# A change to a kernel

A Trainium2 kernel in Tile for eight cores. Each change is traced through the code before it is run; then its result is given, and at the end why.

## The inputs

From the reference program:

~~~python
kernel_name = 'mk_decoder_preln_d1_seqx_r4_75b89a'
~~~

The reference program's inputs, by name, type and shape, before any split over the cores:

~~~text
x: bfloat16 [4, 512, 512]
ctx_1024: bfloat16 [4, 512, 256]
L0_attn_Wq: bfloat16 [512, 2048]
L0_attn_Wk: bfloat16 [512, 128]
L0_attn_Wv: bfloat16 [512, 128]
L0_attn_Wo: bfloat16 [2048, 512]
L0_xattn_in_proj_w: bfloat16 [512, 256]
L0_xattn_conv_w: bfloat16 [512, 1, 4]
L0_xattn_conv_b: bfloat16 [512]
L0_xattn_x_proj_w: bfloat16 [48, 512]
L0_xattn_dt_proj_w: bfloat16 [512, 16]
L0_xattn_dt_proj_b: bfloat16 [512]
L0_xattn_A_log: bfloat16 [512, 16]
L0_xattn_D: bfloat16 [512]
L0_ffn_gate_w: bfloat16 [32, 512]
L0_ffn_gate_bias: bfloat16 [32]
L0_ffn_fc1_w: bfloat16 [256, 512]
L0_ffn_fc2_w: bfloat16 [512, 256]
L0_ffn_w1: bfloat16 [32, 256, 256]
L0_ffn_w2: bfloat16 [32, 256, 256]
L0_ffn_shared_up_w: bfloat16 [1024, 512]
L0_ffn_shared_down_w: bfloat16 [512, 1024]
~~~

## The kernel

This version passes the check below.

~~~python
from contextlib import ExitStack
import numpy as np
import ml_dtypes
import concourse.bass as bass
from concourse import mybir
from concourse.libnrt import get_dma_mask_from_physical, logical_to_physical_core_id
F32 = mybir.dt.float32
BF = mybir.dt.bfloat16
F16 = mybir.dt.float16
AF = mybir.ActivationFunctionType
ALU = mybir.AluOpType
PSUM = bass.MemoryType.PSUM
POOL = mybir.EngineType.Pool
PAIR = ("core_a", "core_b")
ALL = ("core_a", "core_b", "hbm")
SCALE = float(1.0 / np.sqrt(128.0))
def input_shard_spec():
    return {
        "x": (PAIR, None, None),
        "ctx_1024": (PAIR, None, None),
        "L0_ffn_w1": (ALL, None, None),
        "L0_ffn_w2": (ALL, None, None),
        "L0_ffn_shared_up_w": (ALL, None),
        "L0_ffn_shared_down_w": (None, ALL),
    }
def _route(arm, peer):
    src = arm.logical
    dst = src - src % 8 + peer
    ps = logical_to_physical_core_id(src)
    pd = logical_to_physical_core_id(dst)
    return pd % 8, arm.pa.rid, get_dma_mask_from_physical(ps, pd)
def _consts():
    eye = np.eye(128, dtype=np.float32)
    mk = np.zeros((2, 128, 2, 128), np.float32)
    mk[0, :, 0] = eye
    mk[1, :, 1] = eye
    ic = np.zeros((128, 160), np.float32)
    ic[:, 0:128] = eye
    for n in range(32):
        ic[16 + n, 128 + n] = 1
        ic[80 + n, 128 + n] = 1
    return mk, ic
def _sz(dt):
    return 4 if dt == F32 else 2
def kernel(tc, ins, outs):
    nc = tc.nc
    out = outs[0]
    x = ins["x"]
    ctx = ins["ctx_1024"]
    W = {k.split("_", 2)[2] if k.startswith("L0_") else k: v for k, v in ins.items()}
    bf = ml_dtypes.bfloat16
    mk_np, ic_np = _consts()
    hS = nc.sync.partition_id() % 2
    own = bass.ds(hS, 1)
    hV = nc.vector.partition_id() % 2
    ownV = bass.ds(hV, 1)
    with ExitStack() as st:
        P = st.enter_context(tc.tile_pool(name="P", bufs=1))
        PS = st.enter_context(tc.tile_pool(name="PS", bufs=1, space=PSUM))
        DR = st.enter_context(tc.tile_pool(name="DR", bufs=1, space=bass.MemoryType.DRAM))
        nm = [0]
        def T(shape, dt, name, off, bufs=1):
            return P.tile(shape, dt, name=name, tag=name, bufs=bufs, offset=off)
        class Region:
            def __init__(self, base, size):
                self.p, self.end = base, base + size
            def __call__(self, shape, dt, name, bufs=1):
                n = _sz(dt) * int(np.prod(shape[1:]))
                n = (n + 31) // 32 * 32
                off = self.p
                self.p += n * bufs
                assert self.p <= self.end, (name, self.p, self.end)
                if bufs > 1:
                    return lambda: T(shape, dt, name, off, bufs)
                return T(shape, dt, name, off)
        def ps(tag, bufs, shape=(128, 512), dt=F32):
            nm[0] += 1
            return PS.tile(list(shape), dt, name=f"{tag}{nm[0]}", tag=tag, bufs=bufs)
        K = 1024
        base = [0]
        def region(size):
            size = int(size)
            r = base[0]
            base[0] += size
            return r, size
        cst = region(106.75 * K)
        rW, rA, rE, rM, rD, rX = (region(k * K) for k in (16, 16, 27, 10, 24, 8))
        C = Region(*cst)
        every = C([128, 8, 5120], BF, "every")
        gpar = C([128, 2, 2, 128], F32, "gpar")
        xdr = C([112, 512], F32, "xdr")
        gath = nc.dram_tensor("gath", [2, 8, 128, 512], BF).ap()
        cc = st.enter_context(
            tc.collective(
                replica_groups=[list(range(8))],
                shared_outs=[every[:], gpar[:], xdr[:], gath],
                sems=6,
            )
        )
        s_w, s_x, s_g, s_o = cc.sems[0], cc.sems[1], cc.sems[2:4], cc.sems[4:6]
        def cnt(src, dst):
            return bin(get_dma_mask_from_physical(
                logical_to_physical_core_id(src), logical_to_physical_core_id(dst)
            )).count("1")
        def pair_send(dst, srcs, sem):
            for arm in tc.SwitchCoreId([POOL], n=128):
                r = arm.logical % 8
                tp, rid, mask = _route(arm, r ^ 1)
                cc.remote_dma(
                    dst, srcs[r % 2], remote_sem=sem, pid=tp, routing_id=rid, dma_engine_mask=mask
                )
                cc.wait_inc(sem, cnt(arm.logical ^ 1, arm.logical), acquire=[dst], expected_ns=4000)
        A = Region(rD[0] + 4 * K, 28 * K)
        D = Region(*rD)
        xnT = D([128, 4, 512], F16, "xnT")
        E = Region(*rE)
        blk = "(j two p) {0} -> two p j {1}"
        inw = A([128, 2, 256], BF, "inw")
        ctx_sb = A([128, 4, 256], BF, "ctx_sb")
        idc = C([128, 160], BF, "idc")
        xs = C([128, 2, 2, 512], BF, "xs")
        cw = C([128, 2, 4], BF, "cw")
        cb = C([128, 2], BF, "cb")
        xpw = A([48, 2, 128], BF, "xpw")
        dtw = C([128, 2, 112], BF, "dtw")
        dtb = C([128, 2], BF, "dtb")
        dpar = C([128, 2], BF, "dpar")
        alog = C([128, 2, 16], BF, "alog")
        wk = A([128, 4, 128], BF, "wk")
        wv = A([128, 4, 128], BF, "wv")
        nc.vector.memset(dtw[:], 0.0)
        nc.sync.dma_start(out=inw[:], in_=W["in_proj_w"].rearrange("(j two p) d -> two p j d", two=2, p=128)[own])
        nc.scalar.dma_start(out=ctx_sb[:], in_=ctx[0].rearrange("(b p) m -> p b m", p=128))
        nc.scalar.dma_start(out=idc[:], in_=nc.inline_tensor(ic_np.astype(bf), name="c_id")[:, :])
        nc.sync.dma_start(out=cw[:], in_=W["conv_w"].rearrange("(j two p) o t -> two p j (o t)", two=2, p=128)[own])
        nc.sync.dma_start(out=cb[:], in_=W["conv_b"].rearrange("(j two p) -> two p j", two=2, p=128)[own])
        nc.sync.dma_start(out=xpw[:], in_=W["x_proj_w"].rearrange("r (j two p) -> two r j p", two=2, p=128)[own])
        xv = x[0].rearrange("(j two p) d -> p j two d", two=2, p=128)
        for j in range(2):
            nc.scalar.dma_start(out=xs[:, j], in_=xv[:, j])
        dv = W["dt_proj_w"].rearrange("(j two p) r -> two p j r", two=2, p=128)
        nc.sync.dma_start(out=dtw[:, :, 0:16], in_=dv[own])
        nc.sync.dma_start(out=dtb[:], in_=W["dt_proj_b"].rearrange("(j two p) -> two p j", two=2, p=128)[own])
        nc.sync.dma_start(out=alog[:], in_=W["A_log"].rearrange("(j two p) n -> two p j n", two=2, p=128)[own])
        nc.sync.dma_start(out=dpar[:], in_=W["D"].rearrange("(j two p) -> two p j", two=2, p=128)[own])
        nc.sync.dma_start(out=wk[:], in_=W["Wk"].rearrange("(k p) e -> p k e", p=128))
        nc.sync.dma_start(out=wv[:], in_=W["Wv"].rearrange("(k p) e -> p k e", p=128))
        w1n = E([128, 4, 2, 256], BF, "w1n")
        w2n = E([128, 4, 2, 256], BF, "w2n")
        upn = E([128, 4, 128], BF, "upn")
        dnn = E([128, 4, 128], BF, "dnn")
        fc1n = E([128, 2, 512], BF, "fc1n")
        fc2n = E([128, 4, 256], BF, "fc2n")
        gwn = E([32, 512], BF, "gwn")
        xn = E([128, 4, 512], F16, "xn")
        gb = C([128, 32], BF, "gb")
        mk = C([128, 2, 128], F32, "mk")
        nc.sync.dma_start(out=w1n[:], in_=W["w1"].rearrange("e (a p) l -> p e a l", p=128))
        nc.sync.dma_start(out=w2n[:], in_=W["w2"].rearrange("e (a p) l -> p e a l", p=128))
        nc.sync.dma_start(out=upn[:], in_=W["shared_up_w"].rearrange("p (k d) -> p k d", k=4))
        nc.sync.dma_start(out=dnn[:], in_=W["shared_down_w"].rearrange("(k p) i -> p k i", p=128))
        WQ = W["Wq"].rearrange("(k p) e -> p k e", p=128)
        def wload(name, slot, src):
            t = T([128, 4, 512], BF, name, slot)
            nc.sync.dma_start(out=t[:], in_=src)
            return t
        WO = W["Wo"].rearrange("(k p) e -> p k e", p=128)
        wqs = [wload("wq0", rW[0], WQ[:, :, 0:512])]
        nc.sync.dma_start(out=fc1n[:], in_=W["fc1_w"].rearrange("(a p) d -> p a d", p=128))
        nc.sync.dma_start(out=fc2n[:], in_=W["fc2_w"].rearrange("(a p) d -> p a d", p=128))
        nc.sync.dma_start(out=gwn[:], in_=W["gate_w"][:, :])
        nc.sync.dma_start(out=gb[:], in_=W["gate_bias"][:].unsqueeze(0).to_broadcast([128, 32]))
        nc.sync.dma_start(out=mk[:], in_=nc.inline_tensor(mk_np, name="c_mk")[own])
        for k in range(1, 4):
            wqs.append(wload(f"wq{k}", rW[0] + 4 * K * k, WQ[:, :, 512 * k : 512 * (k + 1)]))
        wos = [None, None] + [
            wload(f"wo{k}", rA[0] + (2 + (k - 2)) * 4 * K, WO[:, 4 * k : 4 * k + 4, :]) for k in (2, 3)
        ]
        idb = idc[:, 0:128]
        idh = C([128, 128], F16, "idh")
        nc.vector.tensor_copy(idh[:], idb)
        idf = C([128, 128], F32, "idf")
        nc.gpsimd.tensor_copy(idf[:], idb)
        cbf = C([128, 2], F32, "cbf")
        nc.vector.tensor_copy(cbf[:], cb[:])
        cwf = C([128, 2, 4], F32, "cwf")
        nc.vector.tensor_copy(cwf[:], cw[:])
        mhalf = C([128, 1], F32, "mhalf")
        nc.vector.memset(mhalf[:], -0.5)
        ctxT = A([128, 2, 512], BF, "ctxT")
        inT = A([128, 2, 256], BF, "inT")
        t = ps("m", 2, (128, 2, 512), BF)
        for m in range(2):
            for b in range(4):
                nc.tensor.transpose(
                    t[:, m, b * 128 : (b + 1) * 128], ctx_sb[:, b, m * 128 : (m + 1) * 128], idb
                )
        nc.scalar.copy(ctxT[:], t[:])
        t = ps("m", 2, (128, 2, 256), BF)
        for m in range(2):
            for b in range(2):
                nc.tensor.transpose(
                    t[:, m, b * 128 : (b + 1) * 128], inw[:, b, m * 128 : (m + 1) * 128], idb
                )
        nc.vector.tensor_copy(inT[:], t[:])
        diag = A([128, 8, 128], BF, "diag")
        for e in range(2):
            for k in range(4):
                nc.vector.tensor_scalar(
                    diag[:, e * 4 + k, :], idb, cwf[:, e, k : k + 1], None, ALU.mult
                )
        xpT = A([128, 2, 112], BF, "xpT")
        nc.gpsimd.memset(xpT[:], 0.0)
        t = ps("m", 2, (128, 2, 64), BF)
        for e in range(2):
            nc.tensor.transpose(t[:, e, 0:48], xpw[:, e, :], idb[0:48, 0:48])
        nc.vector.tensor_copy(xpT[:, :, 0:48], t[:, :, 0:48])
        nc.vector.tensor_copy(xpT[:, :, 64:112], t[:, :, 0:48])
        dtT = C([112, 2, 128], BF, "dtT")
        nc.vector.tensor_copy(dtw[:, :, 64:80], dtw[:, :, 0:16])
        t = ps("m", 2, (128, 2, 128), BF)
        for j in range(2):
            nc.tensor.transpose(t[0:112, j, :], dtw[:, j, :], idb)
        nc.vector.tensor_copy(dtT[:], t[0:112, :, :])
        u = C([128, 2, 512], F32, "u")
        xh = A([128, 2, 515], BF, "xh")
        xl = A([128, 2, 515], BF, "xl")
        nc.gpsimd.memset(xh[:, :, 0:3], 0.0)
        nc.gpsimd.memset(xl[:, :, 0:3], 0.0)
        uh = A([128, 2, 512], BF, "uh")
        ul = A([128, 2, 512], BF, "ul")
        for e in range(2):
            p = ps("m", 2)
            for k in range(2):
                nc.tensor.matmul(
                    p[:], lhsT=inT[:, k, e * 128 : (e + 1) * 128], rhs=ctxT[:, k, :],
                    start=(k == 0), stop=(k == 1),
                )
            nc.scalar.copy(xh[:, e, 3:515], p[:])
            nc.vector.tensor_tensor(xl[:, e, 3:515], p[:], xh[:, e, 3:515], ALU.subtract)
            q = ps("S", 2)
            i = 0
            for k in range(4):
                for s in (xh, xl):
                    nc.tensor.matmul(
                        q[:], lhsT=diag[:, e * 4 + k, :], rhs=s[:, e, k : k + 512],
                        start=(i == 0), stop=(i == 7),
                    )
                    i += 1
            nc.scalar.activation(u[:, e, :], q[:], AF.Silu, bias=cbf[:, e : e + 1])
            nc.vector.tensor_copy(uh[:, e, :], u[:, e, :])
            nc.vector.tensor_tensor(ul[:, e, :], u[:, e, :], uh[:, e, :], ALU.subtract)
        p = ps("m", 2)
        for e in range(2):
            for k, s in enumerate((uh, ul)):
                nc.tensor.matmul(
                    p[0:112, :], lhsT=xpT[:, e, :], rhs=s[:, e, :],
                    start=(e == 0 and k == 0), stop=(e == 1 and k == 1),
                )
        xdp = A([112, 512], F32, "xdp")
        nc.scalar.copy(xdp[:], p[0:112, :])
        pair_send(xdr[:], (xdp[:], xdp[:]), s_x)
        f_s6 = C([128, 6], F32, "s6", 4)
        f_mv = C([128, 2], F32, "mv", 4)
        f_rs = C([128, 1], F32, "rs", 4)
        def ln_stats(src):
            s6, mv, rs = f_s6(), f_mv(), f_rs()
            nc.vector.bn_stats(s6[:], src)
            nc.vector.bn_aggr(mv[:], s6[:])
            nc.vector.tensor_scalar(mv[:, 1:2], mv[:, 1:2], 1e-5, None, ALU.add)
            nc.gpsimd.tensor_tensor(rs[:], mv[:, 1:2], mhalf[:], ALU.pow)
            return mv, rs
        for b in range(4):
            mv, rs = ln_stats(xs[:, b // 2, b % 2, :])
            nc.vector.tensor_scalar(
                xn[:, b, :], xs[:, b // 2, b % 2, :], mv[:, 0:1], rs[:], ALU.subtract, ALU.mult
            )
            t = ps("m", 2, (128, 4, 128), F16)
            for k in range(4):
                nc.tensor.transpose(t[:, k, :], xn[:, b, k * 128 : (k + 1) * 128], idh[:])
            nc.scalar.copy(xnT[:, :, b * 128 : (b + 1) * 128], t[:])
        xqT = C([128, 4, 2, 128], F16, "xqT")
        for j in range(2):
            nc.vector.tensor_copy(
                xqT[:, :, j : j + 1, :],
                xnT[:].rearrange("p k (j two q) -> p k j two q", j=2, two=2)[:, :, j, ownV, :],
            )
        kT = C([128, 512], F16, "kT")
        p = ps("m", 2)
        for k in range(4):
            nc.tensor.matmul(p[:], lhsT=wk[:, k, :], rhs=xnT[:, k, :], start=(k == 0), stop=(k == 3))
        nc.scalar.copy(kT[:], p[:])
        va = C([128, 4, 129], F16, "va")
        nc.gpsimd.memset(va[:, :, 128:129], 1.0)
        p = ps("m", 2)
        for b in range(4):
            for k in range(4):
                nc.tensor.matmul(
                    p[:, b * 128 : (b + 1) * 128], lhsT=xnT[:, k, b * 128 : (b + 1) * 128],
                    rhs=wv[:, k, :], start=(k == 0), stop=(k == 3),
                )
        nc.vector.tensor_copy(va[:, :, 0:128], p[:].rearrange("p (b e) -> p b e", b=4))
        mine = T([128, 5120], BF, "mine", rM[0])
        for e in range(4):
            t = ps("m", 2, (128, 1024), BF)
            for kl in range(2):
                for a in range(2):
                    nc.tensor.transpose(
                        t[:, kl * 256 + a * 128 : kl * 256 + (a + 1) * 128],
                        w1n[:, e, a, kl * 128 : (kl + 1) * 128], idb,
                    )
                    nc.tensor.transpose(
                        t[:, 512 + kl * 256 + a * 128 : 512 + kl * 256 + (a + 1) * 128],
                        w2n[:, e, a, kl * 128 : (kl + 1) * 128], idb,
                    )
            (nc.vector.tensor_copy if e % 2 else nc.scalar.copy)(mine[:, e * 1024 : (e + 1) * 1024], t[:])
        t = ps("m", 2, (128, 1024), BF)
        for k in range(4):
            nc.tensor.transpose(t[:, k * 128 : (k + 1) * 128], upn[:, k, :], idb)
            nc.tensor.transpose(t[:, 512 + k * 128 : 512 + (k + 1) * 128], dnn[:, k, :], idb)
        nc.scalar.copy(mine[:, 4096:5120], t[:])
        inc_w = cc.remote_dma_broadcast_einops(
            every[:], mine[:], remote_sem=s_w, repeat="R p f -> S p R f"
        )
        fc1T = C([128, 4, 256], BF, "fc1T")
        fc2T = C([128, 2, 512], BF, "fc2T")
        gwT = C([128, 4, 32], BF, "gwT")
        t = ps("m", 2, (128, 4, 256), BF)
        for k in range(4):
            for a in range(2):
                nc.tensor.transpose(
                    t[:, k, a * 128 : (a + 1) * 128], fc1n[:, a, k * 128 : (k + 1) * 128], idb
                )
        nc.scalar.copy(fc1T[:], t[:])
        t = ps("m", 2, (128, 2, 512), BF)
        for k in range(2):
            for a in range(4):
                nc.tensor.transpose(
                    t[:, k, a * 128 : (a + 1) * 128], fc2n[:, a, k * 128 : (k + 1) * 128], idb
                )
        nc.vector.tensor_copy(fc2T[:], t[:])
        t = ps("m", 2, (128, 4, 32), BF)
        for k in range(4):
            nc.tensor.transpose(t[:, k, :], gwn[:, k * 128 : (k + 1) * 128], idb[0:32, 0:32])
        nc.scalar.copy(gwT[:], t[:])
        xd32 = A([112, 512], F32, "xd32")
        nc.vector.tensor_tensor(xd32[:], xdp[:], xdr[:], ALU.add)
        xd = C([112, 512], BF, "xd")
        nc.vector.tensor_copy(xd[:], xd32[:])
        nc.vector.tensor_tensor(xd[64:112, :], xd32[64:112, :], xd[64:112, :], ALU.subtract)
        dtbf = C([128, 2], F32, "dtbf")
        nc.vector.tensor_copy(dtbf[:], dtb[:])
        dpf = C([128, 2], F32, "dpf")
        nc.vector.tensor_copy(dpf[:], dpar[:])
        dt = T([128, 2, 512], F32, "dt", rX[0])
        dtu = T([128, 2, 512], F32, "dtu", rX[0] + 4 * K)
        for j in range(2):
            p = ps("m", 2)
            nc.tensor.matmul(p[:], lhsT=dtT[:, j, :], rhs=xd[:], start=True, stop=True)
            nc.scalar.activation(dt[:, j, :], p[:], AF.Softplus, bias=dtbf[:, j : j + 1])
            nc.vector.tensor_tensor(dtu[:, j, :], dt[:, j, :], u[:, j, :], ALU.mult)
        aexp = C([128, 2, 16], F32, "aexp")
        nc.scalar.activation(aexp[:], alog[:], AF.Exp)
        aneg = C([128, 2, 16], F32, "aneg")
        nc.vector.tensor_scalar(aneg[:], aexp[:], -1.0, None, ALU.mult)
        for k in range(2):
            wos[k] = wload(f"wo{k}", rW[0] + 4 * K * k, WO[:, 4 * k : 4 * k + 4, :])
        f_pT = D([128, 4, 512], F16, "pT", 2)
        f_qT = D([128, 2, 256], F16, "qT", 2)
        f_o16 = D([128, 2, 2, 128], F16, "o16", 2)
        f_rc = C([128, 2, 1], F32, "rc", 4)
        oTt = D([128, 16, 256], F16, "oT")
        H = [dict() for _ in range(8)]
        def at_q(hp):
            d = H[hp]
            d["q"] = f_qT()
            wq = wqs[hp // 2]
            p = ps("m", 2)
            for a in range(2):
                for k in range(4):
                    c = (hp % 2) * 256 + a * 128
                    nc.tensor.matmul(
                        p[:, a * 256 : (a + 1) * 256], lhsT=wq[:, k, c : c + 128],
                        rhs=xqT[:, k, :, :], start=(k == 0), stop=(k == 3),
                    )
            nc.scalar.copy(d["q"][:], p[:].rearrange("p (a q) -> p a q", a=2))
        def at_s(hp, t4):
            d = H[hp]
            if t4 == 0:
                d["p"] = f_pT()
            s = ps("S", 2)
            nc.tensor.matmul(
                s[:], lhsT=kT[:, t4 * 128 : (t4 + 1) * 128], rhs=d["q"][:], start=True, stop=True
            )
            nc.scalar.activation(d["p"][:, t4, :], s[:], AF.Exp, scale=SCALE)
        def at_av(hp):
            d = H[hp]
            d["av"] = []
            for qb in range(2):
                av = ps("m", 2, (128, 2, 129))
                for a in range(2):
                    for t4 in range(4):
                        c = a * 256 + qb * 128
                        nc.tensor.matmul(
                            av[:, a, :], lhsT=d["p"][:, t4, c : c + 128], rhs=va[:, t4, :],
                            start=(t4 == 0), stop=(t4 == 3),
                        )
                d["av"].append(av)
        def at_norm(hp):
            d = H[hp]
            d["o"] = f_o16()
            for qb in range(2):
                rc = f_rc()
                av = d["av"][qb]
                nc.vector.reciprocal(rc[:], av[:, :, 128:129])
                nc.vector.tensor_tensor(
                    d["o"][:, qb, :, :], av[:, :, 0:128], rc[:].to_broadcast([128, 2, 128]), ALU.mult
                )
        def at_t(hp):
            d = H[hp]
            t = ps("m", 2, (128, 4, 128), F16)
            for a in range(2):
                for qb in range(2):
                    nc.tensor.transpose(t[:, a * 2 + qb, :], d["o"][:, qb, a, :], idh[:])
            nc.scalar.copy(
                oTt[:, 2 * hp : 2 * hp + 2, :].rearrange("p a q -> p (a q)"),
                t[:].rearrange("p a q -> p (a q)"),
            )
        E2 = Region(*rE)
        f_da = E2([128, 2, 256], F32, "da", 4)
        f_ss = E2([128, 2, 256], F32, "ss", 7)
        f_bs = E2([128, 1, 256], F32, "bs", 3)
        f_yt = lambda: T([128, 2, 256], F32, "yt", rE[0] + 8 * K + 14 * K + 3 * K)
        carry = C([128, 16, 2], F32, "carry")
        U = [dict() for _ in range(32)]
        y = [None, None]
        def lsl(i):
            c = i // 16
            return slice(c * 256, (c + 1) * 256)
        def sc_bc(i):
            u_ = [(0, i), (1, i - 2)]
            u_ = [(k, m) for k, m in u_ if 0 <= m < 32]
            bc = ps("bc", 2, (128, 2, 256))
            for k, m in u_:
                col = 128 + 16 * k + m % 16
                nc.tensor.matmul(
                    bc[:, k, :], lhsT=idc[0:112, col : col + 1].to_broadcast([112, 128]),
                    rhs=xd[:, lsl(m)], start=True, stop=True,
                )
            if i < 32:
                bs = f_bs()
                nc.scalar.copy(bs[:, 0, :], bc[:, 0, :])
                U[i]["bs"] = bs
            if i >= 2:
                U[i - 2]["c"] = bc
        def sc_da(i):
            da = f_da()
            U[i]["da"] = da
            for j in range(2):
                nc.scalar.activation(
                    da[:, j, :], dt[:, j, lsl(i)], AF.Exp, scale=aneg[:, j, i % 16 : i % 16 + 1]
                )
        def sc_db(i):
            ss = f_ss()
            U[i]["s"] = ss
            nc.gpsimd.tensor_tensor(
                ss[:], dtu[:, :, lsl(i)], U[i]["bs"][:].to_broadcast([128, 2, 256]), ALU.mult
            )
        def sc_scan(i):
            ss, da = U[i]["s"], U[i]["da"]
            for j in range(2):
                nc.vector.tensor_tensor_scan(
                    ss[:, j, :], da[:, j, :], ss[:, j, :],
                    0.0 if i < 16 else carry[:, i % 16, j : j + 1], ALU.mult, ALU.add,
                )
        def sc_carry(i):
            if i < 16:
                nc.gpsimd.tensor_copy(carry[:, i, :], U[i]["s"][:, :, 255])
        def sc_mul(i):
            ss = U[i]["s"]
            nc.vector.tensor_tensor(
                ss[:], ss[:], U[i]["c"][:, 1:2, :].to_broadcast([128, 2, 256]), ALU.mult
            )
        def sc_add(i):
            if i % 2:
                nc.gpsimd.tensor_tensor(U[i]["s"][:], U[i - 1]["s"][:], U[i]["s"][:], ALU.add)
        def sc_sum(i):
            if i % 2:
                n = i % 16
                if n == 1:
                    y[i // 16] = ps("y", 1, (128, 2, 256))
                nc.tensor.matmul(
                    y[i // 16][:], lhsT=idf[:], rhs=U[i]["s"][:], start=(n == 1), stop=(n == 15)
                )
        def step(i, extras):
            if i + 2 < 34:
                sc_bc(i + 2)
            if i + 2 < 32:
                sc_da(i + 2)
            if 0 <= i - 1 < 32:
                sc_carry(i - 1)
            if i + 1 < 32:
                sc_db(i + 1)
            if i < 32:
                sc_scan(i)
            if 0 <= i - 2 < 32:
                sc_add(i - 2)
            if 0 <= i - 1 < 32:
                sc_mul(i - 1)
            for f in extras:
                f()
            if 0 <= i - 3 < 32:
                sc_sum(i - 3)
        H0 = 2
        for hp in range(H0):
            at_q(hp)
            for t4 in range(4):
                at_s(hp, t4)
            at_av(hp)
            at_norm(hp)
            at_t(hp)
        A2 = Region(*rA)
        x1 = A2([128, 2, 512], F32, "x1")
        z = A2([128, 2, 512], F32, "z")
        x2 = A2([128, 2, 512], F32, "x2")
        f_nb = C([128, 1], F32, "nb", 2)
        OP = [None, None]
        def oproj(qb, lo, hi):
            if lo == 0:
                OP[qb] = ps("m", 2)
            for k in range(lo, hi):
                nc.tensor.matmul(
                    OP[qb][:], lhsT=oTt[:, k, qb * 128 : (qb + 1) * 128], rhs=wos[k // 4][:, k % 4, :],
                    start=(k == 0), stop=(k == 15),
                )
        LS = [None, None]
        def x1_a(qb):
            nc.vector.tensor_tensor(
                x1[:, qb : qb + 1, :], OP[qb][:].unsqueeze(1), xs[:, qb, ownV, :], ALU.add
            )
            LS[qb] = ln_stats(x1[:, qb, :])
        def x1_b(qb):
            mv, rs = LS[qb]
            nb = f_nb()
            nc.vector.tensor_scalar(nb[:], mv[:, 0:1], rs[:], -1.0, ALU.mult, ALU.mult)
            nc.scalar.activation(z[:, qb, :], x1[:, qb, :], AF.Silu, bias=nb[:], scale=rs[:])
        f_g = A2([128, 2, 2, 128], F32, "g", 2)
        def finish_scan(c):
            L = slice(c * 256, (c + 1) * 256)
            g = f_g()
            yt = f_yt()
            for j in range(2):
                nc.vector.scalar_tensor_tensor(
                    yt[:, j, :], u[:, j, L], dpf[:, j : j + 1], y[c][:, j, :], ALU.mult, ALU.add
                )
                nc.vector.tensor_tensor(
                    g[:, :, j, :], yt[:, j, :].rearrange("p (r l) -> p r l", r=2),
                    z[:, j, L].rearrange("p (r l) -> p r l", r=2), ALU.mult,
                )
            pair_send(gpar[:, c], (g[:, 1], g[:, 0]), s_g[c])
            return g
        D2 = Region(*rD)
        f_nf = D2([128, 512], F32, "nf", 1)
        f_nh = D2([128, 512], BF, "nh", 1)
        f_nl = D2([128, 512], BF, "nl", 1)
        f_nxT = D2([128, 4, 128], BF, "nxT", 2)
        f_nlT = D2([128, 4, 128], BF, "nlT", 2)
        f_hs = D2([128, 8, 128], BF, "hs", 2)
        f_rl = D2([128, 2, 2, 128], BF, "rl", 3)
        f_rw = D2([128, 2, 2, 128], BF, "rw", 2)
        f_hT = D2([128, 2, 2, 128], BF, "hT", 2)
        f_xl = D2([128, 2, 128], BF, "xlT", 2)
        f_yl = D2([128, 2, 128], BF, "ylT", 2)
        f_ob = D2([128, 512], BF, "ob", 2)
        f_cwT = D2([32, 128], BF, "cwT", 2)
        GS = {k: C([128, n], F32, "g_" + k) for k, n in
              (("ex", 32), ("sc", 32), ("sb", 32), ("m8", 32), ("gs", 8), ("g8", 8), ("pen", 4),
               ("t8", 8), ("ws", 32), ("sum", 1))}
        f_cwb = C([128, 32], BF, "cwb", 2)
        N = [dict(), dict()]
        def h_x2(j, g):
            p = ps("m", 2)
            for c in range(4):
                jj, hh = c // 2, c % 2
                pc = p[:, c * 128 : (c + 1) * 128]
                nc.tensor.matmul(pc, lhsT=g[:, hh, jj, :], rhs=mk[:, hh, :], start=True, stop=False)
                nc.tensor.matmul(pc, lhsT=gpar[:, j, jj, :], rhs=mk[:, 1 - hh, :], start=False, stop=True)
            nc.vector.tensor_tensor(x2[:, j, :], x1[:, j, :], p[:], ALU.add)
            N[j]["ln"] = ln_stats(x2[:, j, :])
        def h_nf(j):
            mv, rs = N[j]["ln"]
            nf, nh = f_nf, f_nh
            nc.vector.tensor_scalar(nf[:], x2[:, j, :], mv[:, 0:1], rs[:], ALU.subtract, ALU.mult)
            nc.scalar.copy(nh[:], nf[:])
        def h_nl(j):
            nc.vector.tensor_tensor(f_nl[:], f_nf[:], f_nh[:], ALU.subtract)
        def h_t(j, which):
            s = (f_nh, f_nl)[which]
            d = (f_nxT, f_nlT)[which]()
            N[j]["nx" if which == 0 else "nl"] = d
            t = ps("m", 2, (128, 4, 128), BF)
            for k in range(4):
                nc.tensor.transpose(t[:, k, :], s[:, k * 128 : (k + 1) * 128], idb)
            nc.scalar.copy(d[:], t[:])
        def h_gate(j):
            lg = ps("m", 2, (128, 32))
            i = 0
            for s in (N[j]["nx"], N[j]["nl"]):
                for k in range(4):
                    nc.tensor.matmul(
                        lg[:], lhsT=s[:, k, :], rhs=gwT[:, k, :], start=(i == 0), stop=(i == 7)
                    )
                    i += 1
            ex = N[j]["ex"] = GS["ex"]
            nc.scalar.activation(ex[:], lg[:], AF.Exp, scale=-1.0)
        def h_route(j):
            ex = N[j]["ex"]
            sc, sb, m8, gs, g8, pen, t8, wsl_, sm = (GS[k] for k in
                ("sc", "sb", "m8", "gs", "g8", "pen", "t8", "ws", "sum"))
            nc.vector.tensor_scalar(ex[:], ex[:], 1.0, None, ALU.add)
            nc.vector.reciprocal(sc[:], ex[:])
            nc.vector.tensor_tensor(sb[:], sc[:], gb[:], ALU.add)
            for q in range(4):
                nc.vector.max(out=m8[:, 8 * q : 8 * q + 8], in_=sb[:, 8 * q : 8 * q + 8])
            nc.vector.memset(gs[:, 4:8], -1e30)
            m83 = m8[:].rearrange("p (a b) -> p a b", a=4)
            nc.vector.tensor_tensor(gs[:, 0:4], m83[:, :, 0], m83[:, :, 1], ALU.add)
            nc.vector.max(out=g8[:], in_=gs[:])
            nc.vector.tensor_scalar(pen[:], gs[:, 0:4], g8[:, 1:2], -1e30, ALU.is_lt, ALU.mult)
            sb3 = sb[:].rearrange("p (a b) -> p a b", a=4)
            nc.vector.tensor_tensor(
                sb3, sb3, pen[:].unsqueeze(2).to_broadcast([128, 4, 8]), ALU.add
            )
            nc.vector.max(out=t8[:], in_=sb[:])
            nc.vector.scalar_tensor_tensor(wsl_[:], sb[:], t8[:, 7:8], sc[:], ALU.is_ge, ALU.mult)
            nc.vector.tensor_reduce(sm[:], wsl_[:], mybir.AxisListType.X, ALU.add)
            nc.vector.reciprocal(sm[:], sm[:])
            cwb = N[j]["cwb"] = f_cwb()
            nc.vector.tensor_scalar(cwb[:], wsl_[:], sm[:], 2.5, ALU.mult, ALU.mult)
        def h_cw(j):
            cwb = N[j]["cwb"]
            t = ps("m", 2, (128, 128), BF)
            nc.tensor.transpose(t[0:32, :], cwb[:], idb)
            cwT = f_cwT()
            nc.vector.tensor_copy(cwT[:], t[0:32, :])
            cwd = DR.tile([32, 128], BF, name=f"cwd{j}", tag=f"cwd{j}")
            nc.sync.dma_start(out=cwd[:], in_=cwT[:])
            cwbc = T([128, 32, 1, 128], BF, f"cwbc{j}", rE[0] if j else rM[0])
            nc.sync.dma_start(
                out=cwbc[:].rearrange("p a b c -> p (a b c)"),
                in_=cwd[:].rearrange("e t -> (e t)").unsqueeze(0).to_broadcast([128, 4096]),
            )
            N[j]["cw"] = cwbc
        def l_lat(j):
            xlT = N[j]["xl"] = f_xl()
            nxT = N[j]["nx"]
            p = ps("m", 2, (128, 2, 128))
            for a in range(2):
                for k in range(4):
                    nc.tensor.matmul(
                        p[:, a, :], lhsT=fc1T[:, k, a * 128 : (a + 1) * 128], rhs=nxT[:, k, :],
                        start=(k == 0), stop=(k == 3),
                    )
            nc.scalar.copy(xlT[:], p[:])
        def l_up(j, i):
            nxT = N[j]["nx"]
            if i == 0:
                N[j]["hs"] = f_hs()
            p = ps("S", 2, (128, 4, 128))
            for a in range(4):
                for k in range(4):
                    nc.tensor.matmul(
                        p[:, a, :], lhsT=every[:, i + a, 4096 + k * 128 : 4096 + (k + 1) * 128],
                        rhs=nxT[:, k, :], start=(k == 0), stop=(k == 3),
                    )
            rl = f_rl()
            r3 = rl[:].rearrange("p a b t -> p (a b) t")
            nc.scalar.activation(r3, p[:], AF.Relu)
            nc.vector.tensor_tensor(N[j]["hs"][:, i : i + 4, :], r3, r3, ALU.mult)
        def l_down(j):
            acc = N[j]["acc"] = ps("m", 2)
            for i in range(8):
                nc.tensor.matmul(
                    acc[:], lhsT=N[j]["hs"][:, i, :], rhs=every[:, i, 4608:5120], start=(i == 0), stop=False
                )
        def e_up(j, ep):
            p = ps("S", 2, (128, 2, 2, 128))
            w = every[:, ep // 2]
            xlT = N[j]["xl"]
            for e2 in range(2):
                o = ((2 * ep + e2) % 4) * 1024
                for a in range(2):
                    for k in range(2):
                        nc.tensor.matmul(
                            p[:, e2, a, :], lhsT=w[:, o + k * 256 + a * 128 : o + k * 256 + (a + 1) * 128],
                            rhs=xlT[:, k, :], start=(k == 0), stop=(k == 1),
                        )
            rl, rw, hT = f_rl(), f_rw(), f_hT()
            nc.scalar.activation(rl[:], p[:], AF.Relu)
            nc.vector.tensor_tensor(
                rw[:], rl[:], N[j]["cw"][:, 2 * ep : 2 * ep + 2].to_broadcast([128, 2, 2, 128]), ALU.mult
            )
            nc.vector.tensor_tensor(hT[:], rw[:], rl[:], ALU.mult)
            N[j][ep] = hT
        def e_down(j, ep):
            w = every[:, ep // 2]
            hT = N[j][ep]
            if ep == 0:
                N[j]["yl"] = ps("yl", 1, (128, 2, 128))
            yl = N[j]["yl"]
            for e2 in range(2):
                o = ((2 * ep + e2) % 4) * 1024 + 512
                for b in range(2):
                    for a in range(2):
                        nc.tensor.matmul(
                            yl[:, b, :], lhsT=w[:, o + a * 256 + b * 128 : o + a * 256 + (b + 1) * 128],
                            rhs=hT[:, e2, a, :], start=(ep == 0 and e2 == 0 and a == 0 and b == 0),
                            stop=(ep == 15 and e2 == 1 and a == 1), skip_group_check=True,
                        )
        ov = out.rearrange("b (j two p) d -> j b two p d", two=2, p=128)
        def tail(j):
            acc, yl = N[j]["acc"], N[j]["yl"]
            ylT, ob = f_yl(), f_ob()
            nc.scalar.copy(ylT[:], yl[:])
            for b in range(2):
                nc.tensor.matmul(
                    acc[:], lhsT=ylT[:, b, :], rhs=fc2T[:, b, :], start=False, stop=(b == 1)
                )
            nc.vector.tensor_tensor(ob[:], acc[:], x2[:, j, :], ALU.add)
            for arm in tc.SwitchCoreId([POOL, mybir.EngineType.SP], n=128):
                r = arm.logical % 8
                if r == 0:
                    cc.wait_inc(s_o[j], sum(cnt(arm.logical + q, arm.logical) for q in range(1, 8)), acquire=[gath])
                    nc.sync.dma_start(out=ov[j, 0, 0], in_=ob[:])
                    for q in range(1, 8):
                        nc.sync.dma_start(out=ov[j, q // 2, q % 2], in_=gath[j, q])
                else:
                    tp, rid, mask = _route(arm, 0)
                    cc.remote_dma(
                        gath[j, r], ob[:], remote_sem=s_o[j], pid=tp, routing_id=rid, dma_engine_mask=mask
                    )
        G = [None, None]
        X = {i: [] for i in range(40)}
        def add(i, f, *a):
            X[i].append(lambda: f(*a))
        def fin(c):
            G[c] = finish_scan(c)
        for i in range(2 * (8 - H0)):
            hp = H0 + i // 2
            if i % 2 == 0:
                add(i, at_s, hp, 0)
                add(i, at_s, hp, 1)
                if hp < 7:
                    add(i, at_q, hp + 1)
            else:
                if hp - 2 >= H0:
                    add(i, at_t, hp - 2)
                if hp - 1 >= H0:
                    add(i, at_av, hp - 1)
                add(i, at_s, hp, 2)
                add(i, at_s, hp, 3)
                if hp - 1 >= H0:
                    add(i, at_norm, hp - 1)
        b = 2 * (8 - H0)
        add(b, at_t, 6)
        add(b, at_av, 7)
        add(b, at_norm, 7)
        add(b + 1, oproj, 0, 0, 8)
        add(b + 1, at_t, 7)
        add(b + 2, oproj, 0, 8, 16)
        add(b + 2, x1_a, 0)
        add(b + 3, oproj, 1, 0, 8)
        add(b + 3, x1_b, 0)
        add(b + 4, oproj, 1, 8, 16)
        add(b + 4, x1_a, 1)
        add(b + 5, x1_b, 1)
        F = max(19, b + 6)
        add(F, fin, 0)
        F += 3
        add(F, lambda: h_x2(0, G[0]))
        add(F + 1, h_nf, 0)
        add(F + 2, h_nl, 0)
        add(F + 2, h_t, 0, 0)
        add(F + 2, h_t, 0, 1)
        add(F + 3, h_gate, 0)
        add(F + 3, h_route, 0)
        add(F + 3, lambda: cc.wait_inc(s_w, inc_w, acquire=[every[:]]))
        add(F + 3, l_lat, 0)
        add(F + 4, h_cw, 0)
        add(F + 4, l_up, 0, 0)
        add(F + 5, l_up, 0, 4)
        add(F + 6, l_down, 0)
        ne = 0
        for i in range(F + 7, 35):
            add(i, e_up, 0, ne)
            if ne:
                add(i, e_down, 0, ne - 1)
            ne += 1
        with tc.manual_schedule(engines={
            mybir.EngineType.PE, mybir.EngineType.Activation, mybir.EngineType.DVE, POOL,
        }):
            at_q(H0)
            sc_bc(0)
            sc_da(0)
            sc_bc(1)
            sc_da(1)
            sc_db(0)
            for i in range(35):
                step(i, X[i])
            fin(1)
        for ep in range(ne, 16):
            e_up(0, ep)
            e_down(0, ep - 1)
        e_down(0, 15)
        tail(0)
        h_x2(1, G[1])
        h_nf(1)
        h_nl(1)
        h_t(1, 0)
        h_t(1, 1)
        h_gate(1)
        h_route(1)
        h_cw(1)
        l_lat(1)
        l_up(1, 0)
        l_up(1, 4)
        l_down(1)
        for ep in range(16):
            e_up(1, ep)
            if ep:
                e_down(1, ep - 1)
        e_down(1, 15)
        tail(1)
~~~

## The check

Each version is built for the chip and then run in the instruction-level simulator with its race detector on. The run must end, and the outputs must be finite and agree with the reference within bounds. A version can fail by a data race, a semaphore race, a deadlock, NaN or inf, wrong values, a read of memory that it has not written, or a refusal by the build. The simulator fills memory that was never written with NaN and refuses most reads of bytes that still belong to an earlier tile. Tile gives a tile its slot at its first write; tiles of one tag take their slots in the order in which the code first writes them, while other ready work may be reordered; a deadlock over slots is found when the kernel is built.

## Change 1, to the kernel above

~~~diff
--- before.py
+++ after.py
@@ -165,17 +165,12 @@
             nc.sync.dma_start(out=t[:], in_=src)
             return t
         WO = W["Wo"].rearrange("(k p) e -> p k e", p=128)
-        wqs = [wload("wq0", rW[0], WQ[:, :, 0:512])]
+        wqs = [wload(f"wq{k}", rW[0] + 4 * K * k, WQ[:, :, 512 * k : 512 * (k + 1)]) for k in (0, 1)]
         nc.sync.dma_start(out=fc1n[:], in_=W["fc1_w"].rearrange("(a p) d -> p a d", p=128))
         nc.sync.dma_start(out=fc2n[:], in_=W["fc2_w"].rearrange("(a p) d -> p a d", p=128))
         nc.sync.dma_start(out=gwn[:], in_=W["gate_w"][:, :])
         nc.sync.dma_start(out=gb[:], in_=W["gate_bias"][:].unsqueeze(0).to_broadcast([128, 32]))
         nc.sync.dma_start(out=mk[:], in_=nc.inline_tensor(mk_np, name="c_mk")[own])
-        for k in range(1, 4):
-            wqs.append(wload(f"wq{k}", rW[0] + 4 * K * k, WQ[:, :, 512 * k : 512 * (k + 1)]))
-        wos = [None, None] + [
-            wload(f"wo{k}", rA[0] + (2 + (k - 2)) * 4 * K, WO[:, 4 * k : 4 * k + 4, :]) for k in (2, 3)
-        ]
         idb = idc[:, 0:128]
         idh = C([128, 128], F16, "idh")
         nc.vector.tensor_copy(idh[:], idb)
@@ -203,12 +198,44 @@
                     t[:, m, b * 128 : (b + 1) * 128], inw[:, b, m * 128 : (m + 1) * 128], idb
                 )
         nc.vector.tensor_copy(inT[:], t[:])
+        u = C([128, 2, 512], F32, "u")
+        xh = A([128, 2, 515], BF, "xh")
+        xl = A([128, 2, 515], BF, "xl")
+        nc.gpsimd.memset(xh[:, :, 0:3], 0.0)
+        nc.gpsimd.memset(xl[:, :, 0:3], 0.0)
+        uh = A([128, 2, 512], BF, "uh")
+        ul = A([128, 2, 512], BF, "ul")
+        xin = []
+        for e in range(2):
+            p = ps("m", 2)
+            xin.append(p)
+            for k in range(2):
+                nc.tensor.matmul(
+                    p[:], lhsT=inT[:, k, e * 128 : (e + 1) * 128], rhs=ctxT[:, k, :],
+                    start=(k == 0), stop=(k == 1),
+                )
         diag = A([128, 8, 128], BF, "diag")
         for e in range(2):
             for k in range(4):
                 nc.vector.tensor_scalar(
                     diag[:, e * 4 + k, :], idb, cwf[:, e, k : k + 1], None, ALU.mult
                 )
+        for e in range(2):
+            p = xin[e]
+            nc.scalar.copy(xh[:, e, 3:515], p[:])
+            nc.vector.tensor_tensor(xl[:, e, 3:515], p[:], xh[:, e, 3:515], ALU.subtract)
+            q = ps("S", 2)
+            i = 0
+            for s in (xh, xl):
+                for k in range(4):
+                    nc.tensor.matmul(
+                        q[:], lhsT=diag[:, e * 4 + k, :], rhs=s[:, e, k : k + 512],
+                        start=(i == 0), stop=(i == 7),
+                    )
+                    i += 1
+            nc.scalar.activation(u[:, e, :], q[:], AF.Silu, bias=cbf[:, e : e + 1])
+            nc.vector.tensor_copy(uh[:, e, :], u[:, e, :])
+            nc.vector.tensor_tensor(ul[:, e, :], u[:, e, :], uh[:, e, :], ALU.subtract)
         xpT = A([128, 2, 112], BF, "xpT")
         nc.gpsimd.memset(xpT[:], 0.0)
         t = ps("m", 2, (128, 2, 64), BF)
@@ -222,34 +249,6 @@
         for j in range(2):
             nc.tensor.transpose(t[0:112, j, :], dtw[:, j, :], idb)
         nc.vector.tensor_copy(dtT[:], t[0:112, :, :])
-        u = C([128, 2, 512], F32, "u")
-        xh = A([128, 2, 515], BF, "xh")
-        xl = A([128, 2, 515], BF, "xl")
-        nc.gpsimd.memset(xh[:, :, 0:3], 0.0)
-        nc.gpsimd.memset(xl[:, :, 0:3], 0.0)
-        uh = A([128, 2, 512], BF, "uh")
-        ul = A([128, 2, 512], BF, "ul")
-        for e in range(2):
-            p = ps("m", 2)
-            for k in range(2):
-                nc.tensor.matmul(
-                    p[:], lhsT=inT[:, k, e * 128 : (e + 1) * 128], rhs=ctxT[:, k, :],
-                    start=(k == 0), stop=(k == 1),
-                )
-            nc.scalar.copy(xh[:, e, 3:515], p[:])
-            nc.vector.tensor_tensor(xl[:, e, 3:515], p[:], xh[:, e, 3:515], ALU.subtract)
-            q = ps("S", 2)
-            i = 0
-            for k in range(4):
-                for s in (xh, xl):
-                    nc.tensor.matmul(
-                        q[:], lhsT=diag[:, e * 4 + k, :], rhs=s[:, e, k : k + 512],
-                        start=(i == 0), stop=(i == 7),
-                    )
-                    i += 1
-            nc.scalar.activation(u[:, e, :], q[:], AF.Silu, bias=cbf[:, e : e + 1])
-            nc.vector.tensor_copy(uh[:, e, :], u[:, e, :])
-            nc.vector.tensor_tensor(ul[:, e, :], u[:, e, :], uh[:, e, :], ALU.subtract)
         p = ps("m", 2)
         for e in range(2):
             for k, s in enumerate((uh, ul)):
@@ -257,7 +256,7 @@
                     p[0:112, :], lhsT=xpT[:, e, :], rhs=s[:, e, :],
                     start=(e == 0 and k == 0), stop=(e == 1 and k == 1),
                 )
-        xdp = A([112, 512], F32, "xdp")
+        xdp = T([112, 512], F32, "xdp", rW[0] + 8 * K)
         nc.scalar.copy(xdp[:], p[0:112, :])
         pair_send(xdr[:], (xdp[:], xdp[:]), s_x)
         f_s6 = C([128, 6], F32, "s6", 4)
@@ -300,6 +299,26 @@
                     rhs=wv[:, k, :], start=(k == 0), stop=(k == 3),
                 )
         nc.vector.tensor_copy(va[:, :, 0:128], p[:].rearrange("p (b e) -> p b e", b=4))
+        xd32 = A([112, 512], F32, "xd32")
+        nc.vector.tensor_tensor(xd32[:], xdp[:], xdr[:], ALU.add)
+        xd = C([112, 512], BF, "xd")
+        nc.vector.tensor_copy(xd[:], xd32[:])
+        nc.vector.tensor_tensor(xd[64:112, :], xd32[64:112, :], xd[64:112, :], ALU.subtract)
+        dtbf = C([128, 2], F32, "dtbf")
+        nc.vector.tensor_copy(dtbf[:], dtb[:])
+        dpf = C([128, 2], F32, "dpf")
+        nc.vector.tensor_copy(dpf[:], dpar[:])
+        dt = T([128, 2, 512], F32, "dt", rX[0])
+        dtu = T([128, 2, 512], F32, "dtu", rX[0] + 4 * K)
+        for j in range(2):
+            p = ps("m", 2)
+            nc.tensor.matmul(p[:], lhsT=dtT[:, j, :], rhs=xd[:], start=True, stop=True)
+            nc.scalar.activation(dt[:, j, :], p[:], AF.Softplus, bias=dtbf[:, j : j + 1])
+            nc.vector.tensor_tensor(dtu[:, j, :], dt[:, j, :], u[:, j, :], ALU.mult)
+        aexp = C([128, 2, 16], F32, "aexp")
+        nc.scalar.activation(aexp[:], alog[:], AF.Exp)
+        aneg = C([128, 2, 16], F32, "aneg")
+        nc.vector.tensor_scalar(aneg[:], aexp[:], -1.0, None, ALU.mult)
         mine = T([128, 5120], BF, "mine", rM[0])
         for e in range(4):
             t = ps("m", 2, (128, 1024), BF)
@@ -343,28 +362,14 @@
         for k in range(4):
             nc.tensor.transpose(t[:, k, :], gwn[:, k * 128 : (k + 1) * 128], idb[0:32, 0:32])
         nc.scalar.copy(gwT[:], t[:])
-        xd32 = A([112, 512], F32, "xd32")
-        nc.vector.tensor_tensor(xd32[:], xdp[:], xdr[:], ALU.add)
-        xd = C([112, 512], BF, "xd")
-        nc.vector.tensor_copy(xd[:], xd32[:])
-        nc.vector.tensor_tensor(xd[64:112, :], xd32[64:112, :], xd[64:112, :], ALU.subtract)
-        dtbf = C([128, 2], F32, "dtbf")
-        nc.vector.tensor_copy(dtbf[:], dtb[:])
-        dpf = C([128, 2], F32, "dpf")
-        nc.vector.tensor_copy(dpf[:], dpar[:])
-        dt = T([128, 2, 512], F32, "dt", rX[0])
-        dtu = T([128, 2, 512], F32, "dtu", rX[0] + 4 * K)
-        for j in range(2):
-            p = ps("m", 2)
-            nc.tensor.matmul(p[:], lhsT=dtT[:, j, :], rhs=xd[:], start=True, stop=True)
-            nc.scalar.activation(dt[:, j, :], p[:], AF.Softplus, bias=dtbf[:, j : j + 1])
-            nc.vector.tensor_tensor(dtu[:, j, :], dt[:, j, :], u[:, j, :], ALU.mult)
-        aexp = C([128, 2, 16], F32, "aexp")
-        nc.scalar.activation(aexp[:], alog[:], AF.Exp)
-        aneg = C([128, 2, 16], F32, "aneg")
-        nc.vector.tensor_scalar(aneg[:], aexp[:], -1.0, None, ALU.mult)
-        for k in range(2):
-            wos[k] = wload(f"wo{k}", rW[0] + 4 * K * k, WO[:, 4 * k : 4 * k + 4, :])
+        with tc.manual_schedule(engines={mybir.EngineType.SP}):
+            for k in (2, 3):
+                wqs.append(wload(f"wq{k}", rW[0] + 4 * K * k, WQ[:, :, 512 * k : 512 * (k + 1)]))
+            wos = [None, None] + [
+                wload(f"wo{k}", rA[0] + k * 4 * K, WO[:, 4 * k : 4 * k + 4, :]) for k in (2, 3)
+            ]
+            for k in range(2):
+                wos[k] = wload(f"wo{k}", rW[0] + 4 * K * k, WO[:, 4 * k : 4 * k + 4, :])
         f_pT = D([128, 4, 512], F16, "pT", 2)
         f_qT = D([128, 2, 256], F16, "qT", 2)
         f_o16 = D([128, 2, 2, 128], F16, "o16", 2)
@@ -511,7 +516,7 @@
                 f()
             if 0 <= i - 3 < 32:
                 sc_sum(i - 3)
-        H0 = 2
+        H0 = 0
         for hp in range(H0):
             at_q(hp)
             for t4 in range(4):
@@ -545,20 +550,24 @@
             nc.vector.tensor_scalar(nb[:], mv[:, 0:1], rs[:], -1.0, ALU.mult, ALU.mult)
             nc.scalar.activation(z[:, qb, :], x1[:, qb, :], AF.Silu, bias=nb[:], scale=rs[:])
         f_g = A2([128, 2, 2, 128], F32, "g", 2)
-        def finish_scan(c):
+        YT = [None, None]
+        def fin_a(c):
             L = slice(c * 256, (c + 1) * 256)
-            g = f_g()
-            yt = f_yt()
+            YT[c] = yt = f_yt()
             for j in range(2):
                 nc.vector.scalar_tensor_tensor(
                     yt[:, j, :], u[:, j, L], dpf[:, j : j + 1], y[c][:, j, :], ALU.mult, ALU.add
                 )
+        def fin_b(c):
+            L = slice(c * 256, (c + 1) * 256)
+            G[c] = g = f_g()
+            yt = YT[c]
+            for j in range(2):
                 nc.vector.tensor_tensor(
                     g[:, :, j, :], yt[:, j, :].rearrange("p (r l) -> p r l", r=2),
                     z[:, j, L].rearrange("p (r l) -> p r l", r=2), ALU.mult,
                 )
             pair_send(gpar[:, c], (g[:, 1], g[:, 0]), s_g[c])
-            return g
         D2 = Region(*rD)
         f_nf = D2([128, 512], F32, "nf", 1)
         f_nh = D2([128, 512], BF, "nh", 1)
@@ -743,8 +752,6 @@
         X = {i: [] for i in range(40)}
         def add(i, f, *a):
             X[i].append(lambda: f(*a))
-        def fin(c):
-            G[c] = finish_scan(c)
         for i in range(2 * (8 - H0)):
             hp = H0 + i // 2
             if i % 2 == 0:
@@ -775,7 +782,8 @@
         add(b + 4, x1_a, 1)
         add(b + 5, x1_b, 1)
         F = max(19, b + 6)
-        add(F, fin, 0)
+        add(19, fin_a, 0)
+        add(F, fin_b, 0)
         F += 3
         add(F, lambda: h_x2(0, G[0]))
         add(F + 1, h_nf, 0)
@@ -807,7 +815,8 @@
             sc_db(0)
             for i in range(35):
                 step(i, X[i])
-            fin(1)
+            fin_a(1)
+            fin_b(1)
         for ep in range(ne, 16):
             e_up(0, ep)
             e_down(0, ep - 1)
~~~

### Trace

1. Hunks in diff order.
 - wq0 and wq1 are loaded early. The early loads of wq2, wq3, wo2 and wo3 go away.
 - `u, xh, xl, uh, ul` and their memsets move ahead of `diag`. The input projection fills two "m" banks kept in `xin`. The conv loop takes all of `xh`, then all of `xl`. The old block is removed.
 - `xdp` moves from region A to `rW[0] + 8 * K`.
 - The `xd32` to `aneg` block moves before `mine`.
 - wq2, wq3, wo2, wo3, wo0 and wo1 load under `manual_schedule` on SP.
 - `H0` becomes 0, so all eight head pairs run inside the scan.
 - `finish_scan` splits into `fin_a` and `fin_b`, with new step numbers.

2. Projection and conv. The "m" tag has two banks. The order of first writes is the ctxT transposes, the inT transposes, `xin[0]`, `xin[1]`, then the xpT transposes. `xin[0]` needs the ctxT copy done and `xin[1]` needs the inT copy done. Can two held banks block? The next "m" writer is the xpw transpose, which comes after the conv loop. It waits for the xh copy and xl subtract of e=0, and neither needs a further "m" bank. Each bank holds 512 fp32, which is 2 KiB. The conv group still issues eight matmuls with `start=(i == 0)` and `stop=(i == 7)`. The sum's order changes, its terms do not. `xl` reads one PSUM input and one SBUF input, so the operand rule holds.

3. Region A offsets, in bytes: inw 0, ctx_sb 1024, xpw 3072, wk 3584, wv 4608, ctxT 5632, inT 7680, xh 8704, xl 10784, uh 12864, ul 14912, diag 16960, xpT 19008, xd32 19456 to 21504. The limit is 28672, so it fits. `dt` starts at rX, which is A offset 20480, and `dtu` at 24576. Does `dt` overwrite something that the j=1 matmul still needs? dtT lies in region C, clear of `dt`. `dt` overlaps only xd32, whose last reader is the subtract into `xd[64:112, :]`. The matmul before the Softplus reads `xd`, so that read precedes the write by data dependence.

4. Attention tiles over A. pT covers A 0 to 8192, qT 8192 to 10240, o16 10240 to 12288, oT 12288 to 20480. They now sit on different old tiles (xh, xl, uh, ul, diag, xpT, part of xd32). Every reader of those comes before `at_q` in the code, the last being the subtract into `xd[64:112, :]`, and none needs an attention result. No cycle arises.

5. `xdp` at rW+8K to rW+10K lies inside wq2 (rW+8K to 12K). Who writes there first? The early wq2 load is gone. The copy from `p[0:112, :]` writes it. The remote DMA and `nc.vector.tensor_tensor(xd32[:], xdp[:], xdr[:], ALU.add)` read it, and only later does the code load wq2. Both are tracked tiles of pool P at declared offsets, so wq2's first write waits for every accessor of `xdp`, the send included. wq0 and wq1 occupy rW 0 to 8K, clear of it.

6. SP order: wq2, wq3, wo2, wo3, wo0, wo1. Can SP's fixed order close a cycle?
 - wq2 waits for the xdp exchange, which depends on early loads and the peer's send. The peer's send does not depend on this core's wq2.
 - wo2 and wo3 take rA+8K and rA+12K, free so far.
 - wo0 waits for the reads of wq0 in `at_q(0)` and `at_q(1)`, issued before the loop and in step 0.
 - wo1 waits for `at_q(3)`, in step 4. `at_q(4)` in step 6 needs wq2, which stands earlier on SP.
 - The first use of wo0 is `oproj(0, 0, 8)` in step 17.
 The later SP work is `h_cw` and the output, so none of it is a prerequisite. How the builder combines two manual blocks on disjoint engines is not printed, but the dependence graph has no cycle.

7. Schedule with H0=0. b=16. Step 0: at_s(0,0), at_s(0,1), at_q(1). Step 3: at_av(0), at_s(1,2), at_s(1,3), at_norm(0). Step 4: at_s(2,0) takes pT's first slot again, last read by at_av(0) in step 3. at_q(2) in step 2 reuses qT of pair 0, last read by at_s(0,3) in step 1. o16 of pair 0 is read by at_t(0) in step 5 and reused by at_norm(2) in step 7. Step 15: at_t(5), at_av(6), at_s(7,2), at_s(7,3), at_norm(6). Step 16: at_t(6), at_av(7), at_norm(7). Step 17: oproj(0,0,8), which needs pairs 0 to 3 only, then at_t(7). Step 18 finishes oproj(0), after at_t(7).

8. "m" banks in steps 17 to 20: OP[0] holds one while at_t(7) uses the other. x1_a(0) frees it in step 18. OP[1] lives in steps 19 and 20. No third bank is demanded.

9. The single "y" bank. F = max(19, 22) = 22. Would the late F stall PE? sc_sum(15) stops y[0] in step 18, and sc_sum(17) first writes y[1] in step 20. `add(19, fin_a, 0)` puts the readers of y[0] on DVE in step 19, ahead of that. DVE in step 19 needs only x1_b's `rs` and sc_sum(15), both earlier. The bank is freed in time.

10. `yt` has one slot at rE+25K, 2 KiB, ending exactly at 27K. It is written in step 19 and read by fin_b in step 22. fin_a(1) rewrites it after the loop. fin_b needs z: x1_b(0) in step 19, x1_b(1) in step 21. `g` lies at rA+12K over wo3, and x2 at rA+8K over wo2. Both are last read by oproj(1, 8, 16) in step 20, before steps 22 and 25.

11. Tail of the scan: F becomes 25. h_x2 25, h_nf 26, transposes 27, gate, route and l_lat 28, h_cw 29, l_up 29 and 30, l_down 31. The range 32 to 34 gives e_up for 0, 1 and 2, so ne=3, and the outer loop continues from 3 with e_down(0, 2). All keys lie below 40. D2 tiles from step 26 cover oT, pT and xnT, done by step 20. `G` is bound before fin_b runs, and no call to `fin` is left.

12. Semaphores: the sends on s_x and s_g[c], and the wait on s_w with inc_w, keep their counts. Each pair exchange happens once per slot. Pool meets fin_b(0) in step 22 and the s_w wait in step 28 on all cores alike, so no core waits for a peer that waits for it.

13. Weighing: no certain fault was found. The riskiest accesses are wq2 over `xdp`, closed by the tracked readers before the SP loads, and y[1] over y[0], closed by `add(19, fin_a, 0)`. The remaining doubt is a build deadlock from fixing SP's order around wo0 and wo1. The forecast is that it passes.

Verdict before the run: it passes the check (chance of passing: 77 in 100).

### Result

The version passed the check.

## Why change 1 passed

A near version deadlocked:

~~~text
concourse.bass_interp.DeadlockException: Deadlock detected!
Tile y116_1559 (needed by I-1560, InstMatmult from kernel.py::497) is waiting for a slot of tag 'y' of pool 'PS' (bufs=1); all of that tag's slots are held by y49_931.
If the tiles on a line above must be live at the same time, raise bufs= for their tag or give some of them another tag.
Core 0, ins I-1562, InstMatmult from kernel.py::451 deadlocked waiting for instruction I-1560, InstMatmult from kernel.py::497 to start in instruction I-1562
Core 0, ins I-1563, InstMatmult from kernel.py::451 deadlocked waiting for instruction I-1562, InstMatmult from kernel.py::451 to start in instruction I-1563
[cut]
~~~

From that version to this one:

~~~diff
--- before.py
+++ after.py
@@ -551,12 +551,17 @@
             nc.scalar.activation(z[:, qb, :], x1[:, qb, :], AF.Silu, bias=nb[:], scale=rs[:])
         f_g = A2([128, 2, 2, 128], F32, "g", 2)
-        def finish_scan(c):
+        YT = [None, None]
+        def fin_a(c):
             L = slice(c * 256, (c + 1) * 256)
-            g = f_g()
-            yt = f_yt()
+            YT[c] = yt = f_yt()
             for j in range(2):
                 nc.vector.scalar_tensor_tensor(
                     yt[:, j, :], u[:, j, L], dpf[:, j : j + 1], y[c][:, j, :], ALU.mult, ALU.add
                 )
+        def fin_b(c):
+            L = slice(c * 256, (c + 1) * 256)
+            G[c] = g = f_g()
+            yt = YT[c]
+            for j in range(2):
                 nc.vector.tensor_tensor(
                     g[:, :, j, :], yt[:, j, :].rearrange("p (r l) -> p r l", r=2),
@@ -564,5 +569,4 @@
                 )
             pair_send(gpar[:, c], (g[:, 1], g[:, 0]), s_g[c])
-            return g
         D2 = Region(*rD)
         f_nf = D2([128, 512], F32, "nf", 1)
@@ -749,6 +753,4 @@
         def add(i, f, *a):
             X[i].append(lambda: f(*a))
-        def fin(c):
-            G[c] = finish_scan(c)
         for i in range(2 * (8 - H0)):
             hp = H0 + i // 2
@@ -781,5 +783,6 @@
         add(b + 5, x1_b, 1)
         F = max(19, b + 6)
-        add(F, fin, 0)
+        add(19, fin_a, 0)
+        add(F, fin_b, 0)
         F += 3
         add(F, lambda: h_x2(0, G[0]))
@@ -813,5 +816,6 @@
             for i in range(35):
                 step(i, X[i])
-            fin(1)
+            fin_a(1)
+            fin_b(1)
         for ep in range(ne, 16):
             e_up(0, ep)
~~~

The riskiest place is tag `y`, which `ps("y", 1, (128, 2, 256))` gives one slot. PE, Activation, DVE and Pool run in code order inside the loop. With F = 22, `sc_sum(15)` closes `y[0]` in step 18 and `sc_sum(17)` first writes `y[1]` in step 20. `add(19, fin_a, 0)` puts the DVE reads of `y[0]` in step 19, so the slot is freed before PE needs it.

The near version had `add(F, fin, 0)`, so `y[0]` was read only in step 22. There the cycle closes. `sc_sum(17)` waits for `finish_scan(0)` on DVE. Ahead of that on DVE stands `sc_mul(21)` of step 22, which needs the bank written by `sc_bc(23)`. PE has `sc_bc(23)` in step 21, behind `sc_sum(17)`.

The message says this: `y116_1559`, needed by I-1560, waits while `y49_931` holds the only slot, and I-1562 and I-1563 wait behind I-1560. That these two are the matmuls of `sc_bc(23)` is likely; the message does not name the function.

The rule, from the message and the code: for a single-slot tag, the slot's last reader must not stand, on a fixed-order engine, behind work that needs the next tile's writer to have run. Splitting the function keeps `fin_b`, which needs `z`, at step 22.

On a chip. No chip run of this version is shown, and a pass in the simulator leaves that open.

The trace in hindsight. The forecast was right, and step 9 decided it: readers of `y[0]` in step 19, next writer in step 20.

Step 6, "none of it is a prerequisite": `h_cw` loads `N[j]["cw"]`, which `e_up` reads from step 32; this closes no cycle.

Step 9, "needs only x1_b's `rs` and sc_sum(15)": DVE in step 19 also runs `sc_scan(19)` and `sc_mul(18)`. Their inputs from other engines come from `sc_carry(3)` in step 4, from `sc_da(19)` in step 17 and from `sc_db(19)` and `sc_bc(20)` in step 18, so the conclusion stands.

Step 12, "Pool meets" the `s_w` wait in step 28: that `wait_inc` executes nothing; later uses of `every` wait.

The pass settles steps 6 and 13's doubt about SP order around wo0 and wo1, in the build.

To carry over. When work is delayed inside a fixed-order schedule, check for each single-slot tag that the old tile's last reader comes before the next tile's first writer, and that nothing ahead of that reader on its engine needs work queued behind that writer.
